# A change to a kernel

A Trainium2 kernel in raw Bass for eight cores. Each change is traced through the code before it is run; then its result is given, and at the end why.

## The inputs

From the reference program:

~~~python
kernel_name = 'mk_hybrid_d1_jaxref_r4_8f8ef9'
~~~

The reference program's inputs, by name, type and shape, before any split over the cores:

~~~text
L0_attn_a_x: float32 [8, 1024, 256]
L0_attn_a_wq: float32 [256, 256]
L0_attn_a_wk: float32 [256, 256]
L0_attn_a_wv: float32 [256, 256]
L0_attn_a_wo: float32 [256, 256]
L0_attn_a_wg1: float32 [256, 128]
L0_attn_a_wg2: float32 [128, 256]
L0_attn_a_norm_w: float32 [256]
L0_attn_b_Wq: float32 [256, 256]
L0_attn_b_bq: float32 [256]
L0_attn_b_Wk: float32 [256, 256]
L0_attn_b_bk: float32 [256]
L0_attn_b_Wv: float32 [256, 256]
L0_attn_b_bv: float32 [256]
L0_attn_b_Wo: float32 [256, 256]
L0_attn_b_bo: float32 [256]
L0_ffn_w_gate: float32 [704, 256]
L0_ffn_w_up: float32 [704, 256]
L0_ffn_w_down: float32 [256, 704]
~~~

## The kernel

This version passes the check below. Parts that the changes do not touch are left out, as marked.

~~~python
import numpy as np
from contextlib import ExitStack
import concourse.bass as bass
from concourse import mybir
F32 = mybir.dt.float32
BF16 = mybir.dt.bfloat16
I32 = mybir.dt.int32
ALU = mybir.AluOpType
ACT = mybir.ActivationFunctionType
AX = mybir.AxisListType
P = 128
D = 256
KD = D // P
INNER = 704
# ... lines 15 to 21 left out
class Sems:
    def __init__(self, nc, ctx, prefix):
        self.nc, self.ctx, self.prefix, self.made = nc, ctx, prefix, {}
    def __getitem__(self, name):
        if name not in self.made:
            self.made[name] = self.ctx.enter_context(self.nc.semaphore(f"{self.prefix}_{name}"))
        return self.made[name]
    def reset(self):
        made = list(self.made.values())
        def share(engine, n):
            for semaphore in made[n::5]:
                engine.sem_clear(semaphore)
        with self.nc.Block() as block:
            @block.sync
            def _(sp):
                share(sp, 0)
            @block.scalar
            def _(act):
                share(act, 1)
            @block.vector
            def _(dve):
                share(dve, 2)
            @block.gpsimd
            def _(pool):
                share(pool, 3)
            @block.tensor
            def _(pe):
                share(pe, 4)
class Quantised:
    def __init__(self, name, made, n, data, scale, inv, magic, out):
        self.name, self.made, self.n, self.data = name, made, n, data
# ... lines 53 to 57 left out
class Quantiser:
    def __init__(self, nc, done, q):
        self.nc, self.done, self.q = nc, done, q
    def largest(self, dve, j):
        q, p = self.q, j % 2
        dve.wait_ge(self.done[q.made], j + 1)
# ... lines 64 to 116 left out
        self.nc, self.x, self.minus_half = nc, mem["x"], mem["minus_half"]
        self.done, self.b = Sems(nc, ctx, tag), buffers
# ... lines 119 to 122 left out
        p, done = j % 2, self.done
# ... lines 124 to 129 left out
        p, done, rstd = j % 2, self.done, self.b["rstd"]
# ... lines 131 to 137 left out
        p, done = j % 2, self.done
# ... lines 139 to 147 left out
def in_slots(slot, first, end, unroll=2):
    for t in range(first, end):
        slot(t, t % unroll)
def ffn_phase(nc, mem, tag, tiles, weights, front, attention=None, stores=(), stored=None):
    HB = INNER // FP4_BLOCK
    HK = -(-INNER // P)
    tail = INNER - (HK - 1) * P
    HALF = INNER // 2
    x = mem["x"]
    with ExitStack() as ctx:
        done = front.done
        def sb(name, shape, dt=F32):
            return ctx.enter_context(nc.sbuf_tensor(f"{tag}_{name}", shape, dt))
        def ps(name, shape, dt=F32):
            return ctx.enter_context(nc.psum_tensor(f"{tag}_{name}", shape, dt))
        def there(j):
            return 0 <= j < tiles
        ident, minus_half = mem["ident"], mem["minus_half"]
# ... lines 166 to 195 left out
        block = phase.enter_context(nc.Block())
        @block.sync
        def _(sp):
            if proj:
                sp.wait_ge(attention["filled"], 2 * 16)
                parts_out(sp, attention, done["p_part2"], 0)
                rows_in(sp, attention, 0)
                parts_out(sp, attention, done["p_part2"], 1)
            for n, (to, source) in enumerate(stores):
                sp.wait_ge(done["x"], tiles * (n + 1) // len(stores))
                sp.dma_start(to, source).then_inc(stored, 16)
            if stores:
                sp.wait_ge(stored, 16 * len(stores))
        @block.vector
        def _(dve):
            V = nc.vector
            def gated(j, p):
                dve.wait_ge(done["silu"], j + 1)
                dve.wait_ge(done["up"], j + 1)
# ... lines 215 to 257 left out
            def slot(t, p):
# ... lines 259 to 262 left out
                for n in range(STAGES):
# ... lines 264 to 267 left out
                    if n == 3 and there(t - 2):
                        j = t - 2
                        dve.wait_ge(done["down"], j + 1)
# ... lines 271 to 295 left out
        def _(pool):
            G = nc.gpsimd
# ... lines 298 to 350 left out
        def _(act):
# ... lines 352 to 357 left out
            def project_qk_out(c):
# ... lines 359 to 361 left out
                A(proj.qk[:, c % 2, :], proj.bank(c, "qk"), ACT.Copy).then_inc(done["p_qk_out"], 1)
# ... lines 363 to 378 left out
            def slot(t, p):
                if there(t + 1):
                    act.wait_ge(done["gate"], t + 2)
# ... lines 382 to 388 left out
                if there(t - 1):
                    act.wait_ge(done["h_turned"], t)
                    if t - 1 >= 2:
                        act.wait_ge(done["down"], t - 2)
# ... lines 393 to 395 left out
                if there(t + 2):
                    act.wait_ge(done["x_turned"], t + 3)
                    if t + 2 >= 2:
                        act.wait_ge(done["up"], t + 1)
# ... lines 400 to 410 left out
        def _(pe):
# ... lines 412 to 432 left out
                    last = nc.tensor.matmul(proj.bank(c, "qk"), proj.xnT[:, k, :], proj.w["qkv"][:, k, 0:2 * D],
                                            start=k == 0, stop=k == KD - 1)
# ... lines 435 to 456 left out
            def slot(t, p):
                if there(t + 1):
# ... lines 459 to 463 left out
                    last.then_inc(done["gate"], 1)
# ... lines 465 to 469 left out
                if there(t - 1):
# ... lines 471 to 473 left out
                    for k in range(HK):
                        rows = tail if k == HK - 1 else P
# ... lines 476 to 478 left out
                if there(t + 2):
# ... lines 480 to 484 left out
                    for k in range(KD):
                        last = nc.tensor.transpose(xT_ps[:, k, :], xq[:, p, k * P:(k + 1) * P],
                                                   ident[:, :])
# ... lines 488 to 490 left out
                if there(t + 1):
                    project(up_ps, wuT, 1 - p, 1).then_inc(done["up"], 1)
# ... lines 493 to 496 left out
                if there(t - 1):
# ... lines 498 to 501 left out
                    for k in range(HK):
                        rows = tail if k == HK - 1 else P
                        last = nc.tensor.matmul(down_ps, hqT[0:rows, 1 - p, k, :],
                                                wdT[0:rows, k, :], start=k == 0, stop=k == HK - 1)
                    last.then_inc(done["down"], 1)
# ... lines 507 to 511 left out
BATCH, CHUNKS = 1, 8
CORES = 8
HEADS_A = 2
STATE_SCALE = (2.0 * P) ** -0.5
PI32 = float(np.float32(3.141592653589793))
PI_1 = 201.0 / 64.0
PI_2 = float(np.round((np.pi - PI_1) * 2.0 ** 22) / 2.0 ** 22)
PI_3 = float(np.pi - PI_1 - PI_2)
# ... lines 520 to 525 stand in the diff
FIRST_TURN_SLOT = CHUNKS - 1
FFN_HK = -(-INNER // P)
WEIGHT_COLS = 2 * FFN_HK * D + KD * INNER
WEIGHT_PIECES = -(-WEIGHT_COLS // WEIGHT_PIECE)
TURN_GROUPS = {FIRST_TURN_SLOT: ([], [0, 1]), FIRST_TURN_SLOT + 1: ([2, 3], [4, 5]),
               FIRST_TURN_SLOT + 2: ([6, 7], [8])}
def weight_groups(held):
    wgT, wuT, wdT = held
    tail = INNER - (FFN_HK - 1) * P
    groups = []
    for t, wT in enumerate((wgT, wuT)):
        for r in range(0, FFN_HK, 2):
            blocks = [((t * FFN_HK + r + e) * D + k * P, P, tail if r + e == FFN_HK - 1 else P)
# ... lines 539 to 541 left out
            else:
                copies = [(P, lambda bank: bank.rearrange("p (k n) -> p k n", k=KD)[:, :, 0:P + tail],
                           wT[:, :, r * P:INNER])]
            groups.append((blocks, copies))
    first = 2 * FFN_HK * D
    for r in range(KD):
        blocks = [(first + r * INNER + k * P, P, P) for k in range(4)]
        groups.append((blocks, [(P, lambda bank: bank.rearrange("p (k n) -> p k n", k=4),
                                 wdT[:, 0:4, r * P:(r + 1) * P])]))
    blocks = [(first + r * INNER + k * P, tail if k == FFN_HK - 1 else P, P) for k in (4, 5) for r in range(KD)]
    groups.append((blocks, [(P, lambda bank: bank[:, 0:D], wdT[:, 4, :]),
                            (tail, lambda bank: bank[0:tail, D:2 * D], wdT[0:tail, 5, :])]))
    return groups
def gla_phase(nc, mem, tag, tiles, w, loads, lent, held, attention, front):
    x = mem["x"]
    H2 = HEADS_A * P
    with ExitStack() as ctx:
        done = Sems(nc, ctx, tag)
        def sb(name, shape, dt=F32):
            return ctx.enter_context(nc.sbuf_tensor(f"{tag}_{name}", shape, dt))
        def ps(name, shape, dt=F32):
            return ctx.enter_context(nc.psum_tensor(f"{tag}_{name}", shape, dt))
# ... lines 564 to 567 left out
        ident, ident_b, minus_half = mem["ident"], mem["ident_b"], mem["minus_half"]
# ... lines 569 to 581 left out
        g1 = sb("g1", [P, DEEP, P])
        gate = sb("gate", [P, DEEP, D])
# ... lines 584 to 600 left out
        state = sb("state", [P, BATCH, HEADS_A, P])
        state_s = sb("state_s", [P, BATCH, HEADS_A, P], BF16)
        turns = sb("turns", [P, BATCH, HEADS_A])
        ones = sb("ones", [P, P])
        minus_one = sb("minus_one", [P, 1])
        mask = sb("mask", [P, NL, HEADS_A, P // 2], I32)
        eye2 = sb("eye2", [P, HEADS_A, P])
# ... lines 608 to 610 left out
        w_magic = spare[:, 2 * WB:2 * WB + 2 * WEIGHT_PIECE].rearrange("p (a n) -> p a n", a=2)
# ... lines 612 to 616 left out
        u_ps = ps("u_ps", [P, 2, HEADS_A, P])
# ... lines 618 to 624 left out
        o_ps = bank6[:, 0, :].rearrange("p (h n) -> p h n", h=HEADS_A)
# ... lines 626 to 629 left out
        diag_ps = score_ps[:, 0, 0:H2].rearrange("p (h n) -> p h n", h=HEADS_A)
        def piece(n):
            first, end = n * WEIGHT_PIECE, min((n + 1) * WEIGHT_PIECE, WEIGHT_COLS)
            return slice(first, end), slice(first // FP4_BLOCK, end // FP4_BLOCK), end - first
# ... lines 634 to 638 left out
        def level_ps(i):
            return score_ps[:, int(i >= LATE), 0:H2 // 2].rearrange("p (h n) -> p h n", h=HEADS_A)
        def halves(ap, L):
            return ap.rearrange("p (b a l) -> p b a l", a=2, l=L)
        def products(p, i):
            n = H2 >> i
            at = 2 * H2 - 2 * n
# ... lines 646 to 667 stand in the diff
            for n, (name, order) in enumerate((("KT", "p h t -> p (h t)"), ("QT", "p a h t -> p (a h t)"))):
                if name == "QT":
                    sp.wait_ge(done["w_turned"], len(groups))
                sp.dma_start(attention[name][ROWS:P].rearrange(order).bitcast(F32),
                             loads["fills"][n]).then_inc(attention["filled"], 16)
            for loaded, count in loads["later_counts"]:
                sp.wait_ge(loaded, count)
        @block.vector
# ... lines 676 to 683 stand in the diff
                    dve.wait_ge(done["xn"], j - DEEP + 1)
                V.bn_aggr(mv[:, p, :], stats[:, p, :]).then_inc(done["moments"], 1)
            def query(j, p):
# ... lines 687 to 689 left out
                V.scalar_tensor_tensor(q0[:, p, :], z_ps[:, 0:2, :].rearrange("p a n -> p (a n)"),
                                       STATE_SCALE, sig[:, p, :], ALU.mult,
# ... lines 692 to 697 stand in the diff
                    last = V.tensor_tensor_scan(turn[:, p, hd, :], sign[:, j % 2, hd * P:(hd + 1) * P],
                                                ones[:, :], turns[:, j % BATCH, hd:hd + 1], ALU.add,
                                                ALU.mult)
                last.then_inc(done["turn"], 1)
            def decays(j, p):
                dve.wait_ge(done["turn"], j + 1)
                V.tensor_copy(turns[:, j % BATCH, :], turn[:, p, :, P - 1]).then_inc(done["turns"], 1)
                dve.wait_ge(done["flip"], j + 1)
                if j >= DEEP:
                    dve.wait_ge(done["state"], j - DEEP + 1)
# ... lines 708 to 721 left out
            def query_level(j, p, i):
# ... lines 723 to 727 left out
                L = LEVELS[i - 1]
                dve.wait_ge(done["scores%d" % (i - 1)], j + 1)
                first = product_pairs(p, i - 1)[:, :, 0].unsqueeze(2).to_broadcast([P, H2 // 2 // L, L])
                second, second_s = (halves(ap[:, p, :], L)[:, :, 1, :] for ap in (qq, qs))
                V.tensor_tensor(second, second, first, ALU.mult)
# ... lines 733 to 738 stand in the diff
            def take_level(j, p, i):
                L = LEVELS[i]
# ... lines 741 to 748 left out
            def gate_output(j, p):
                dve.wait_ge(done["o_sum"], j + 1)
                dve.wait_ge(done["gate"], j + 1)
                if j >= DEEP:
                    dve.wait_ge(done["o_turned"], j - DEEP + 1)
                V.tensor_tensor(o[:, p, :], o_ps.rearrange("p a n -> p (a n)"), gate[:, p, :],
# ... lines 755 to 759 left out
            def next_state(j, p):
                dve.wait_ge(done["state_sums"], j + 1)
                for s, kept in ((0, state), (1, state_s)):
                    for hd in range(HEADS_A):
                        last = V.scalar_tensor_tensor(
                            kept[:, j % BATCH, hd, :], kept[:, j % BATCH, hd, :],
                            products(p, NL)[:, hd:hd + 1], u_ps[:, s, hd, :], ALU.mult, ALU.add)
                last.then_inc(done["state"], 1)
            def add_output(j):
# ... lines 769 to 776 stand in the diff
                dve.wait_ge(done["w_amax"], n + 1)
                b = piece(n)[1]
# ... lines 779 to 792 left out
            def weights_powers(n):
# ... lines 794 to 796 left out
                c, _, size = piece(n)
# ... lines 798 to 824 left out
            def slot(t, p):
# ... lines 826 to 885 left out
                    take_level(t, p, 2)
                weights(t, "rescale")
# ... lines 888 to 893 stand in the diff
            for n, name in enumerate(("mask_q", "mask_k")):
                V.tensor_copy(attention["w"][name][:], loads["score_masks"][:, n, :])
            front.x_rows.rescale(dve, front.READY - 1)
# ... lines 897 to 902 stand in the diff
                G.tensor_tensor(products(p, i), pairs[:, :, 0], pairs[:, :, 1],
                                ALU.mult).then_inc(done["prod%d" % i], 1)
            def key_starts(j, p):
# ... lines 906 to 909 left out
                G.tensor_tensor(ks[:, p, :], kk[:, p, :], delta[:, p, :], ALU.mult).then_inc(done["ks0"], 1)
            def key_level(j, p, i):
                L = LEVELS[i - 1]
                pool.wait_ge(done["scores%d" % (i - 1)], j + 1)
                second = product_pairs(p, i - 1)[:, :, 1].unsqueeze(2).to_broadcast([P, H2 // 2 // L, L])
                first, first_s = (halves(ap[:, p, :], L)[:, :, 0, :] for ap in (kk, ks))
                G.tensor_tensor(first, first, second, ALU.mult)
                G.tensor_tensor(first_s, first_s, second, ALU.mult).then_inc(done["ks%d" % i], 1)
            def minus_root(j, p, name, spread, out, shift, moments):
                pool.wait_ge(done[moments], j + 1)
# ... lines 920 to 925 stand in the diff
                G.tensor_scalar(shift[:, p, :], spread[:, p, 0:1], out[:, p, :], -1.0, ALU.mult,
                                ALU.mult).then_inc(done[name], 1)
# ... lines 928 to 931 left out
            def weights_shift(n):
                pool.wait_ge(done["w_magic"], n + 1)
                c, magic = piece(n)[0], w_magic[:, n % 2, 0:piece(n)[2]]
                G.tensor_tensor(ffn_rows[:, c], ffn_rows[:, c], magic, ALU.add).then_inc(done["w_shifted"], 1)
            def weights_round(n):
                pool.wait_ge(done["w_shifted"], n + 1)
                c, magic = piece(n)[0], w_magic[:, n % 2, 0:piece(n)[2]]
                G.tensor_tensor(ffn_rows[:, c], ffn_rows[:, c], magic, ALU.subtract).then_inc(done["w_rounded"], 1)
            def fill_values():
                G.memset(attention["V"][:], 0.0).then_inc(done["v_filled"], 1)
                pool.wait_ge(done["v_filled"], 1)
                G.memset(attention["V"][:, :, 0:HEADS_B * VW].rearrange(
                    "p c (h n) -> p c h n", n=VW)[:, :, :, DH:DH + 1], 1.0).then_inc(done["v_filled"], 1)
            def slot(t, p):
# ... lines 946 to 982 left out
                for n in PIECES.get(t, ()):
                    weights_shift(n)
# ... lines 985 to 990 stand in the diff
            A = nc.scalar.activation
            def keys_out(j, p):
# ... lines 993 to 1003 left out
            def normalise_output(j, p):
                act.wait_ge(done["orstd"], j + 1)
                A(o[:, p, :], o[:, p, :], ACT.Identity, bias=oshift[:, p, :],
# ... lines 1007 to 1012 stand in the diff
                A(magic, magic, ACT.Copy, bias=ROUND, scale=ROUND).then_inc(done["w_magic"], 1)
            def normed_out(j, p):
                act.wait_ge(done["x_turned"], j + 1)
                if j >= DEEP:
                    act.wait_ge(done["vg"], j - DEEP + 1)
                A(xnT[:, p, :, :], xT_ps, ACT.Copy).then_inc(done["xnT"], 1)
            def gates(j, p):
# ... lines 1020 to 1028 left out
                  ACT.Sigmoid).then_inc(done["sig"], 1)
                act.wait_ge(done["kk"], j + 1)
                if j >= DEEP:
# ... lines 1032 to 1037 stand in the diff
                act.wait_ge(done["sign"], j + 1)
                A(flip[:, p, :], sign[:, j % 2, :], ACT.Square).then_inc(done["turns_sign"], 1)
                act.wait_ge(done["turns_sign"], j + 1)
                A(flip[:, p, :], flip[:, p, :], ACT.Copy, bias=1.0, scale=-2.0).then_inc(done["flip"], 1)
            def values_out(j, p):
                act.wait_ge(done["vg"], j + 1)
                if j >= DEEP:
                    act.wait_ge(done["state_sums"], j - DEEP + 1)
                    act.wait_ge(done["g2"], j - DEEP + 1)
                A(g1[:, p, :], g1_ps, ACT.Copy).then_inc(done["g1"], 1)
# ... lines 1048 to 1050 left out
            def output_gate(j, p):
                act.wait_ge(done["g2"], j + 1)
                if j >= DEEP:
                    act.wait_ge(done["o"], j - DEEP + 1)
                A(gate[:, p, :], g2_ps, ACT.Sigmoid).then_inc(done["gate"], 1)
            def angles(j, p):
                act.wait_ge(done["turn"], j + 1)
                if j >= DEEP:
                    act.wait_ge(done["ks%d" % NL], j - DEEP + 1)
                    act.wait_ge(done["qs%d" % NL], j - DEEP + 1)
                A(delta[:, p, :], turn[:, p, :, :].rearrange("p a n -> p (a n)"), ACT.Copy,
# ... lines 1062 to 1067 stand in the diff
                    last = A(oT[:, p, k, :], oT_ps[:, k, :], ACT.Copy, scale=w["norm"][:, k:k + 1])
                last.then_inc(done["oT"], 1)
            def weights_out(n):
                act.wait_ge(done["w_turned"], n + 1)
                for rows, form, target in groups[n][1]:
# ... lines 1073 to 1107 left out
            in_slots(slot, -2, tiles + 2, DEEP)
        @block.tensor
        def _(pe):
# ... lines 1111 to 1116 stand in the diff
                    last = nc.tensor.transpose(xT_ps[:, k, :], xn[:, p, k * P:(k + 1) * P], ident[:, :])
                last.then_inc(done["x_turned"], 1)
            def diagonal(j, p):
# ... lines 1120 to 1124 left out
                for hd in range(HEADS_A):
                    s = slice(hd * P, (hd + 1) * P)
                    mm(diag_ps[:, hd, :], kk[:, p, s], q0[:, p, s], start=True, stop=False)
                    last = mm(diag_ps[:, hd, :], ks[:, p, s], qd[:, p, s], start=False, stop=True)
                last.then_inc(done["diag"], 1)
            def scores(j, p, i):
                L = LEVELS[i]
# ... lines 1132 to 1138 left out
                for hd in range(HEADS_A):
                    s = slice(hd * P, (hd + 1) * P)
                    out = level_ps(i)[:, hd, :].rearrange("p (b l) -> p b l", l=L)
                    mm(out, kk[:, p, s], halves(qq[:, p, s], L)[:, :, 1, :], start=True, stop=False)
                    last = mm(out, ks[:, p, s], halves(qs[:, p, s], L)[:, :, 1, :], start=False, stop=True)
# ... lines 1144 to 1149 stand in the diff
                    s = slice(hd * P, (hd + 1) * P)
                    nc.tensor.transpose(kT_ps[:, s], kk[:, p, s], ident[:, :])
                    last = nc.tensor.transpose(ksT_ps[:, s], ks[:, p, s], ident_b[:, :])
                last.then_inc(done["k_turned"], 1)
            def outputs(j, p):
# ... lines 1155 to 1157 left out
                if j >= 1:
                    pe.wait_ge(done["oT"], j)
                    pe.wait_ge(done["state"], j)
                for hd in range(HEADS_A):
                    s = slice(hd * P, (hd + 1) * P)
                    mm(o_ps[:, hd, :], att[:, p, hd, :], v[:, p, s], start=True, stop=False)
                    mm(o_ps[:, hd, :], qq[:, p, s], state[:, j % BATCH, hd, :], start=False, stop=False)
                    last = mm(o_ps[:, hd, :], qs[:, p, s], state_s[:, j % BATCH, hd, :], start=False,
                              stop=True)
                last.then_inc(done["o_sum"], 1)
            def state_sums(j, p):
                pe.wait_ge(done["kT"], j + 1)
                pe.wait_ge(done["vb"], j + 1)
                for hd in range(HEADS_A):
                    s = slice(hd * P, (hd + 1) * P)
                    mm(u_ps[:, 0, hd, :], kT[:, p, s], v[:, p, s], start=True, stop=True)
                    last = mm(u_ps[:, 1, hd, :], ksT[:, p, s], vb[:, p, s], start=True, stop=True)
# ... lines 1175 to 1181 stand in the diff
                for n in range(4):
                    for k in range(KD):
                        last = mm(z_ps[:, n, :], w["qk"][:, n // 2, k, (n % 2) * P:(n % 2 + 1) * P],
# ... lines 1185 to 1190 stand in the diff
                    mm(v_ps, xnT[:, p, k, :], w["v"][:, k, :], start=k == 0, stop=k == KD - 1)
                for k in range(KD):
                    last = mm(g1_ps, w["g1"][:, k, :], xnT[:, p, k, :], start=k == 0, stop=k == KD - 1)
                last.then_inc(done["vg"], 1)
            def project_gate(j, p):
                pe.wait_ge(done["v"], j + 1)
                mm(g2_ps, g1[:, p, :], w["g2"][:, :], start=True, stop=True).then_inc(done["g2"], 1)
            def turn_output(j, p):
                pe.wait_ge(done["on"], j + 1)
                for k in range(KD):
                    last = nc.tensor.transpose(oT_ps[:, k, :], o[:, p, k * P:(k + 1) * P], ident[:, :])
# ... lines 1202 to 1208 left out
            def turn_weights(n):
# ... lines 1210 to 1212 left out
                if n == 1:
                    pe.wait_ge(done["gate"], tiles)
                if n >= 2:
                    pe.wait_ge(done["w_moved"], n - 1)
                for at, (first, cols, kept) in enumerate(groups[n][0]):
                    last = nc.tensor.transpose(turn_banks[n % 2][0:cols, at * P:at * P + kept],
                                               ffn_rows[0:kept, first:first + cols], ident[0:kept, 0:kept])
# ... lines 1220 to 1267 left out
HEADS_B, DH = 16, 16
# ... lines 1269 to 1277 left out
QHALF = 512
# ... lines 1279 to 1285 left out
PHASES = [(qh, g) for qh in range(2) for g in range(GROUPS)]
# ... lines 1287 to 1295 left out
EARLY_UNITS = UNITS_END[0] + 3 * len(phase_units(1)) // 4
# ... lines 1297 to 1303 left out
def step_cost(m):
    ph, kt = STEPS[m]
    first = max(0, kt * P - PHASES[ph][0] * QHALF)
    return STEP_WEIGHT * GROUP * (2 * (QHALF - first) + P * (kt * P >= PHASES[ph][0] * QHALF))
def schedule():
    u, first, ends = EARLY_UNITS, [], [0]
# ... lines 1310 to 1350 left out
        self.w, self.done = attention["w"], done
# ... lines 1352 to 1356 left out
        self.qk = sb("p_qk", [P, 2, 2 * D])
# ... lines 1358 to 1383 left out
def rows_in(engine, attention, half):
# ... lines 1385 to 1387 left out
    for a, dst, parts in ((0, attention["QT"][:, half], PARTS_Q),
                          (1, attention["KT"][:, :, tokens], PARTS_K)):
        row = 0
        for first, end in parts:
            rows = (end - first) * DH
# ... lines 1393 to 1396 left out
def attention_phase(nc, mem, tag, attention, front):
    x = mem["x"]
    w, QT, KT, V = (attention[n] for n in ("w", "QT", "KT", "V"))
    with ExitStack() as ctx:
        done = Sems(nc, ctx, tag)
        def sb(name, shape, dt=F32):
            return ctx.enter_context(nc.sbuf_tensor(f"{tag}_{name}", shape, dt))
        def ps(name, shape, dt=F32):
            return ctx.enter_context(nc.psum_tensor(f"{tag}_{name}", shape, dt))
        ident, ident_b = mem["ident"], mem["ident_b"]
# ... lines 1407 to 1430 left out
        block = phase.enter_context(nc.Block())
        @block.sync
        def _(sp):
            for ph, (qh, g) in enumerate(PHASES):
                sp.wait_ge(done["max_rows"], ph + 1)
                sp.dma_start(QT[ROWS:ROWS + 2, qh, g * GROUP:(g + 1) * GROUP, :].rearrange(
                    "s h (i q) -> s (h i) q", q=P), max_rows[:, :]).then_inc(done["max_in"], 16)
        @block.vector
        def _(dve):
# ... lines 1440 to 1502 left out
        def _(pool):
            rows_in(pool, attention, 1)
            for c in range(TILES_B):
                if c == HALF_TILES:
                    for j in range(front.READY):
                        front.deviation(pool, j)
                    for j in range(front.READY):
                        front.x_rows.round_all(pool, j)
                pool.wait_ge(done["x_sum"], c + 1)
                nc.gpsimd.tensor_tensor(x[:, c, :], x[:, c, :], w["bo"][:, :], ALU.add).then_inc(done["x"], 1)
        @block.scalar
        def _(act):
            A = nc.scalar.activation
            def take_half(ph):
                act.wait_ge(done["weighted"], PHASE_STARTS[ph + 1] if ph + 1 < len(PHASES) else len(STEPS))
                if ph > 0:
                    act.wait_ge(done["OT_turned"], ph)
                A(OT[:, :], OT_ps[:, :], ACT.Copy).then_inc(done["OT"], 1)
            def rows_out(ph):
                act.wait_ge(done["max_turned"], ph + 1)
                if ph > 0:
                    act.wait_ge(done["max_in"], 16 * ph)
                A(max_rows[:, :], misc_max, ACT.Copy).then_inc(done["max_rows"], 1)
            def turned_out(c):
                act.wait_ge(done["att_turned"], c + 1)
                if c >= 2:
                    act.wait_ge(done["out"], c - 1)
                A(attT[:, c % 2, :, :], turn_bank(c)[:, 0:D].rearrange("p (k t) -> p k t", t=P),
                  ACT.Copy).then_inc(done["attT"], 1)
            rows_out(0)
            for m, (ph, s) in enumerate(STEPS):
                cs = first_query(m)
                for hh in range(GROUP):
                    if hh == 2 and s == 0 and ph > 0:
                        take_half(ph - 1)
                    act.wait_ge(done["scores"], GROUP * m + hh + 1)
                    if m >= 2:
                        act.wait_ge(done["weighted"], m - 1)
                    A(PT[:, m % 2, hh, cs:QHALF], ST[:, (GROUP * m + hh) % SCORE_RING, cs:QHALF],
                      ACT.Exp, scale=SCALE_B).then_inc(done["exp"], 1)
                if m in MAX_STEPS[1:]:
                    rows_out(MAX_STEPS.index(m, 1))
                if m in OUT_STEPS:
                    turned_out(OUT_STEPS.index(m))
            take_half(len(PHASES) - 1)
            for c in range(HALF_TILES, TILES_B):
                turned_out(c)
        @block.tensor
        def _(pe):
# ... lines 1552 to 1567 left out
            def wait_misc(use, n):
# ... lines 1569 to 1571 left out
            def turn_maxima(ph):
                pe.wait_ge(done["max_parts"], ph + 1)
                wait_misc("max", ph)
                nc.tensor.transpose(misc_max, max_parts[:, :, :].rearrange("p s n -> p (s n)"),
                                    ident_b[:, :]).then_inc(done["max_turned"], 1)
# ... lines 1577 to 1642 left out
            for m, (ph, s) in enumerate(STEPS):
# ... lines 1644 to 1651 left out
                if m in MAX_STEPS[1:]:
                    turn_maxima(MAX_STEPS.index(m, 1))
                if m in OUT_STEPS:
                    turn_output(OUT_STEPS.index(m))
                if m - 1 in OUT_STEPS:
                    project_output(OUT_STEPS.index(m - 1))
# ... lines 1658 to 1674 left out
def hybrid_block(nc, x_in, out, a, b, f, consts):
    HK = -(-INNER // P)
    tail = INNER - (HK - 1) * P
    with ExitStack() as ctx:
        def sb(name, shape, dt=F32):
            return ctx.enter_context(nc.sbuf_tensor(name, shape, dt))
        def sem(name):
            return ctx.enter_context(nc.semaphore(name))
        x = sb("x_all", [P, BATCH * CHUNKS, D])
        mem = {"x": x, "ident": sb("ident", [P, P]), "ident_b": sb("ident_b", [P, P], BF16),
               "minus_half": sb("minus_half", [P, 1])}
# ... lines 1686 to 1693 stand in the diff
            return v.rearrange("(a n) -> a n", a=1).to_broadcast([P, D])
        def wt(name, shape, dt=F32):
            return sb("att_w_" + name, shape, dt)
        att_w = {"qkv": wt("qkv", [P, KD, 3 * D]), "bias": wt("bias", [P, 3 * D]),
                 "cos": wt("cos", [P, TILES_B, DH]), "sin": wt("sin", [P, TILES_B, DH]),
                 "wo": wt("wo", [P, KD, D]), "bo": wt("bo", [P, D]),
                 "mask_q": wt("mask_q", [P, P], BF16), "mask_k": wt("mask_k", [P, P], BF16)}
        attention = {"w": att_w, "QT": sb("att_QT", [P, 2, HEADS_B, QHALF], BF16),
                     "KT": sb("att_KT", [P, HEADS_B, SEQ], BF16),
                     "V": sb("att_V", [P, TILES_B, (HEADS_B - 1) * VW + VCOLS]),
                     "rows_in": [sem("att_rows_in_%d" % half) for half in range(2)], "parts_out": sem("att_parts_out"),
                     "filled": sem("att_filled"),
                     "spread": nc.dram_tensor("att_spread", (2, 3, DH, HEADS_B, SEQ), BF16, kind="Internal").ap()}
        att_loads = [(att_w[n][:], consts[n]) for n in ("cos", "sin")]
        for n, (wm, bm) in enumerate((("Wq", "bq"), ("Wk", "bk"), ("Wv", "bv"))):
            att_loads += [(att_w["qkv"][:, :, n * D:(n + 1) * D], by_rows(b[wm])),
                          (att_w["bias"][:, n * D:(n + 1) * D], to_all(b[bm]))]
        att_loads += [(att_w["wo"][:], by_rows(b["Wo"])), (att_w["bo"][:], to_all(b["bo"]))]
        fronts = front_buffers(lambda name, shape: sb("front_" + name, shape))
        front1 = Front(nc, ctx, "ffn1", mem, fronts)
        with ExitStack() as first_half:
            def early(name, shape):
                return first_half.enter_context(nc.sbuf_tensor(name, list(shape), F32))
            masks = early("masks", [P, 2, P])
# ... lines 1718 to 1760 stand in the diff
        attention["part"] = sb("att_part", [P, 2, 2, 3, KD, QHALF], BF16)
        ffn_phase(nc, mem, "ffn1", CHUNKS, ffn_w, front1, attention)
        front2 = Front(nc, ctx, "ffn2", mem, fronts)
        attention_phase(nc, mem, "att", attention, front2)
        ffn_phase(nc, mem, "ffn2", CHUNKS, ffn_w, front2, None,
                  [(out[c * P:(c + 1) * P, :], x[:, c, :]) for c in range(CHUNKS)], stored)
def shape_constants():
    eye = np.eye(P, dtype=np.float32)
    after = np.triu(np.ones((P, P), np.float32), 1) * MASKED
# ... lines 1770 to 1772 left out
    by_tile = lambda t: np.ascontiguousarray(
# ... lines 1774 to 1776 left out
    return {
        "ident": eye,
        "fills": np.repeat(np.array([[TWO_BF16_ONES], [0.0]], np.float32), HEADS_B * SEQ // 2, axis=1),
        "level_masks": np.ascontiguousarray(np.repeat(levels[:, :, None, :], HEADS_A, axis=2).astype(np.int32)),
        "mask_q": after,
        "mask_k": np.ascontiguousarray(after.T),
        "cos": by_tile(np.repeat(cos, 2, axis=1)),
        "sin": by_tile(np.stack([-sin, sin], axis=-1).reshape(SEQ, DH)),
    }
def kernel(**inputs):
# ... lines 1787 to 1790 left out
    def given(name, array):
        arrays[name] = array
        return nc.dram_tensor(name, array.shape, mybir.dt.from_np(array.dtype), kind="ExternalInput").ap()
# ... lines 1794 to 1798 left out
    x_in = nc.dram_tensor("x", tokens.shape[1:], F32, kind="ExternalInput").ap()
    a = {n: plain("L0_attn_a_" + s) for n, s in (("wq", "wq"), ("wk", "wk"), ("wv", "wv"), ("wo", "wo"),
# ... lines 1801 to 1811 left out
    consts = {n: given("const_" + n, t) for n, t in shape_constants().items()}
# ... lines 1813 to 1817 left out
~~~

## The check

Each version is built for the chip and then run in the instruction-level simulator with its race detector on. The run must end, and the outputs must be finite and agree with the reference within bounds. A version can fail by a data race, a semaphore race, a deadlock, NaN or inf, wrong values, a read of memory that it has not written, or a refusal by the build. The simulator fills memory that was never written with NaN and refuses most reads of bytes that still belong to an earlier tile.

## Change 1, to the kernel above

~~~diff
--- before.py
+++ after.py
@@ -520,6 +520,7 @@
 LEVELS = [1, 2, 4, 8, 16, 32, 64]
 NL = len(LEVELS)
 LATE = 4
+MADE = 7
 DEEP = 3
 WEIGHT_PIECE = 640
 PIECES = {slot: (slot + 1,) for slot in range(-1, 6)}
@@ -646,22 +647,15 @@
             return prod[:, p, at:at + n]
         def product_pairs(p, i):
             return products(p, i).rearrange("p (b a) -> p b a", a=2)
-        with nc.Block() as setup:
-            @setup.gpsimd
-            def _(pool):
-                nc.gpsimd.memset(state[:], 0.0)
-                nc.gpsimd.memset(state_s[:], 0.0)
-                nc.gpsimd.memset(turns[:], 0.0)
-                nc.gpsimd.memset(ones[:], 1.0)
-                nc.gpsimd.memset(minus_one[:], -1.0)
-            @setup.vector
-            def _(dve):
-                for hd in range(HEADS_A):
-                    nc.vector.tensor_copy(eye2[:, hd, :], ident[:, :])
         phase = ctx.enter_context(ExitStack())
         block = phase.enter_context(nc.Block())
         @block.sync
         def _(sp):
+            for dst, src, loaded in loads["first"]:
+                sp.dma_start(dst, src).then_inc(loaded, 16)
+            sp.wait_ge(done["zeroed"], 2)
+            for dst, src, loaded in loads["rows_first"]:
+                sp.dma_start(dst, src).then_inc(loaded, 16)
             sp.dma_start(mask[:], loads["level_masks"]).then_inc(done["mask"], 16)
             for dst, src, loaded in loads["later"]:
                 sp.dma_start(dst, src).then_inc(loaded, 16)
@@ -676,8 +670,8 @@
         def _(dve):
             V = nc.vector
             def statistics(j, p):
-                if j == 0:
-                    dve.wait_ge(loads["x"], 16)
+                if j in loads["x_tiles"]:
+                    dve.wait_ge(loads["x"], 16 * loads["x_tiles"].index(j) + 16)
                 V.bn_stats(stats[:, p, :], x[:, j, :]).then_inc(done["stats"], 1)
                 dve.wait_ge(done["stats"], j + 1)
                 if j >= DEEP:
@@ -692,6 +686,8 @@
                                        ALU.mult).then_inc(done["q0"], 1)
             def running_sums(j, p):
                 dve.wait_ge(done["sign"], j + 1)
+                if j == 0:
+                    dve.wait_ge(done["made"], MADE)
                 if j >= 1:
                     dve.wait_ge(done["turns"], j)
                 for hd in range(HEADS_A):
@@ -733,6 +729,8 @@
                 V.tensor_tensor(second_s, second_s, first, ALU.mult).then_inc(done["qs%d" % i], 1)
             def take_diagonal(j, p):
                 dve.wait_ge(done["diag"], j + 1)
+                if j == 0:
+                    dve.wait_ge(done["eye"], HEADS_A)
                 if j >= DEEP:
                     dve.wait_ge(done["o_sum"], j - DEEP + 1)
                 V.tensor_tensor(att[:, p, :, :], diag_ps, eye2[:, :, :], ALU.mult).then_inc(done["att_diag"], 1)
@@ -769,8 +767,8 @@
                 dve.wait_ge(done["out"], j + 1)
                 V.tensor_tensor(x[:, j, :], x[:, j, :], out_ps, ALU.add).then_inc(done["x"], 1)
             def weights_largest(n):
-                if n == 0:
-                    dve.wait_ge(loads["rows"], 5 * 16)
+                if n in loads["row_counts"]:
+                    dve.wait_ge(loads["rows"], 16 * loads["row_counts"][n])
                 V.tensor_reduce(w_scale[:, piece(n)[1]], weight_blocks(n), AX.X, ALU.max,
                                 apply_absolute_value=True).then_inc(done["w_amax"], 1)
             def weights_scales(n):
@@ -888,6 +886,9 @@
                 if nxt:
                     query_starts(t + 1, p_next)
                     query_level(t + 1, p_next, 0)
+            dve.wait_ge(loads["ident"], 16)
+            for hd in range(HEADS_A):
+                V.tensor_copy(eye2[:, hd, :], ident[:, :]).then_inc(done["eye"], 1)
             in_slots(slot, -2, tiles + 2, DEEP)
             add_output(tiles - 1)
             dve.wait_ge(loads["masks"], 2 * 16)
@@ -897,6 +898,17 @@
         @block.gpsimd
         def _(pool):
             G = nc.gpsimd
+            def constants():
+                for kept in loads["pads"]:
+                    G.memset(kept, 0.0).then_inc(done["zeroed"], 1)
+                G.memset(minus_half[:], -0.5).then_inc(done["made"], 1)
+                G.memset(ones[:], 1.0).then_inc(done["made"], 1)
+                G.memset(minus_one[:], -1.0).then_inc(done["made"], 1)
+                G.memset(turns[:], 0.0).then_inc(done["made"], 1)
+                G.memset(state[:], 0.0).then_inc(done["made"], 1)
+                G.memset(state_s[:], 0.0).then_inc(done["made"], 1)
+                pool.wait_ge(loads["ident"], 16)
+                G.tensor_copy(ident_b[:], ident[:]).then_inc(done["made"], 1)
             def key_products(j, p, i):
                 pool.wait_ge(done["decay" if i == 1 else "prod%d" % (i - 1)], j + 1)
                 pairs = product_pairs(p, i - 1)
@@ -920,6 +932,8 @@
                 G.tensor_scalar(out[:, p, :], spread[:, p, 1:2], EPS, None,
                                 ALU.add).then_inc(done["%s_eps" % name], 1)
                 pool.wait_ge(done["%s_eps" % name], j + 1)
+                if j == 0:
+                    pool.wait_ge(done["made"], MADE)
                 G.tensor_tensor(out[:, p, :], out[:, p, :], minus_half[:, :],
                                 ALU.pow).then_inc(done["%s_root" % name], 1)
                 pool.wait_ge(done["%s_root" % name], j + 1)
@@ -985,6 +999,7 @@
                     weights_round(n)
                 if 0 <= t - tiles < front.READY:
                     front.x_rows.round_all(pool, t - tiles)
+            constants()
             in_slots(slot, -2, tiles + 2, DEEP)
         @block.scalar
         def _(act):
@@ -1007,6 +1022,8 @@
                   scale=orstd[:, p, :]).then_inc(done["on"], 1)
             def weights_roundings(n):
                 act.wait_ge(done["w_power"], n + 1)
+                if n == 0:
+                    act.wait_ge(done["made"], MADE)
                 magic = w_magic[:, n % 2, 0:piece(n)[2]]
                 A(magic, magic, ACT.Relu, bias=minus_one[:, :]).then_inc(done["w_over"], 1)
                 act.wait_ge(done["w_over"], n + 1)
@@ -1032,6 +1049,8 @@
                     act.wait_ge(done["decay"], j - DEEP + 1)
                 A(f[:, p, :], kk[:, p, :], ACT.Copy, bias=1.0, scale=-1.0).then_inc(done["f"], 1)
                 act.wait_ge(done["f"], j + 1)
+                if j == 0:
+                    act.wait_ge(done["made"], MADE)
                 if j >= 2:
                     act.wait_ge(done["turn"], j - 1)
                 A(sign[:, j % 2, :], f[:, p, :], ACT.Sign, bias=minus_half[:, :]).then_inc(done["sign"], 1)
@@ -1062,6 +1081,8 @@
                   scale=PI32).then_inc(done["theta"], 1)
             def output_out(j, p):
                 act.wait_ge(done["o_turned"], j + 1)
+                if j == 0:
+                    act.wait_ge(loads["gla"]["out"], 2 * 16)
                 if j >= DEEP:
                     act.wait_ge(done["out"], j - DEEP + 1)
                 for k in range(KD):
@@ -1111,6 +1132,8 @@
             mm = nc.tensor.matmul
             def turn_x(j, p):
                 pe.wait_ge(done["xn"], j + 1)
+                if j == 0:
+                    pe.wait_ge(loads["ident"], 16)
                 if j >= 5:
                     pe.wait_ge(done["x"], j - 4)
                 for k in range(KD):
@@ -1144,6 +1167,8 @@
                 last.then_inc(done["scores%d" % i], 1)
             def turn_keys(j, p):
                 pe.wait_ge(done["ks%d" % NL], j + 1)
+                if j == 0:
+                    pe.wait_ge(done["made"], MADE)
                 if j >= 1:
                     pe.wait_ge(done["kT"], j)
                 for hd in range(HEADS_A):
@@ -1175,7 +1200,7 @@
                 last.then_inc(done["state_sums"], 1)
             def project_qk(j, p):
                 if j == 0:
-                    pe.wait_ge(loads["gla"], loads["gla_count"])
+                    pe.wait_ge(loads["gla"]["qk"], 2 * 16)
                 pe.wait_ge(done["xnT"], j + 1)
                 if j >= 1:
                     pe.wait_ge(done["q0"], j)
@@ -1185,6 +1210,8 @@
                                   xnT[:, p, k, :], start=k == 0, stop=k == KD - 1)
                 last.then_inc(done["z"], 1)
             def project_v(j, p):
+                if j == 0:
+                    pe.wait_ge(loads["gla"]["vg"], 3 * 16)
                 if j >= 1:
                     pe.wait_ge(done["gate"], j)
                 for k in range(KD):
@@ -1686,8 +1713,8 @@
         ffn_shapes = (("wgT", (P, KD, INNER)), ("wuT", (P, KD, INNER)), ("wdT", (P, HK, D)))
         ffn_w = [sb(n, list(s)) for n, s in ffn_shapes]
         x_loaded, rows_loaded, ident_loaded = sem("x_loaded"), sem("rows_loaded"), sem("ident_loaded")
-        gla_loaded, att_loaded = sem("gla_loaded"), sem("att_loaded")
-        masks_loaded, zeroed, stored = sem("masks_loaded"), sem("zeroed"), sem("stored")
+        gla_loaded = {use: sem("gla_loaded_" + use) for use in ("qk", "vg", "out")}
+        att_loaded, masks_loaded, stored = sem("att_loaded"), sem("masks_loaded"), sem("stored")
         def by_rows(m):
             return m.rearrange("(k p) n -> p k n", p=P)
         def to_all(v):
@@ -1718,43 +1745,34 @@
             w = {"qk": early("gla_w_qk", [P, 2, KD, D]), "v": early("gla_w_v", [P, KD, D]),
                  "g1": early("gla_w_g1", [P, KD, P]), "g2": early("gla_w_g2", [P, D]),
                  "o": early("gla_w_o", [P, KD, D]), "norm": early("gla_w_norm", [P, KD])}
-            gla_loads = [(w["qk"][:, 0], by_rows(a["wq"])), (w["qk"][:, 1], by_rows(a["wk"])),
-                         (w["v"][:], by_rows(a["wv"])), (w["g1"][:], by_rows(a["wg1"])),
-                         (w["g2"][:], a["wg2"]), (w["o"][:], by_rows(a["wo"])), (w["norm"][:], a["norm"])]
+            gla_loads = [(w["qk"][:, 0], by_rows(a["wq"]), "qk"), (w["qk"][:, 1], by_rows(a["wk"]), "qk"),
+                         (w["v"][:], by_rows(a["wv"]), "vg"), (w["g1"][:], by_rows(a["wg1"]), "vg"),
+                         (w["g2"][:], a["wg2"], "vg"), (w["norm"][:], a["norm"], "out"),
+                         (w["o"][:], by_rows(a["wo"]), "out")]
             lent = attention["QT"][:].rearrange("p a h t -> p (a h t)").bitcast(F32)
             rows = lent[:, 0:WEIGHT_COLS]
-            with nc.Block() as block:
-                @block.gpsimd
-                def _(pool):
-                    for t in range(2):
-                        nc.gpsimd.memset(rows[:, t * HK * D + (HK - 1) * D:(t + 1) * HK * D],
-                                         0.0).then_inc(zeroed, 1)
-                    nc.gpsimd.memset(mem["minus_half"][:], -0.5)
-                    pool.wait_ge(ident_loaded, 16)
-                    nc.gpsimd.tensor_copy(mem["ident_b"][:], mem["ident"][:])
-                @block.sync
-                def _(sp):
-                    sp.dma_start(mem["ident"][:], consts["ident"]).then_inc(ident_loaded, 16)
-                    sp.dma_start(x[:, :, :], x_in.rearrange("(c p) d -> p c d", p=P)
-                                 ).then_inc(x_loaded, 16)
-                    for dst, src in gla_loads:
-                        sp.dma_start(dst, src).then_inc(gla_loaded, 16)
-                    sp.wait_ge(ident_loaded, 16)
-                    sp.wait_ge(zeroed, 2)
             full = (HK - 1) * P
-            later = [(rows[:, t * HK * D:(t * HK + HK - 1) * D].rearrange("p (r k) -> p r k", k=D),
-                      m[0:full, :].rearrange("(r p) k -> p r k", p=P), rows_loaded)
-                     for t, m in enumerate((f["gate"], f["up"]))]
-            later += [(rows[:, 2 * HK * D:].rearrange("p (r k) -> p r k", k=INNER), by_rows(f["down"]),
-                       rows_loaded)]
-            later += [(rows[0:tail, (t * HK + HK - 1) * D:(t + 1) * HK * D], m[full:INNER, :], rows_loaded)
-                      for t, m in enumerate((f["gate"], f["up"]))]
+            by_tile = x_in.rearrange("(c p) d -> p c d", p=P)
+            first = [(mem["ident"][:], consts["ident"], ident_loaded), (x[:, 0:2, :], by_tile[:, 0:2, :], x_loaded)]
+            first += [(dst, src, gla_loaded[use]) for dst, src, use in gla_loads[0:5]]
+            weight_rows = []
+            for t, m in enumerate((f["gate"], f["up"])):
+                weight_rows += [(rows[:, t * HK * D:(t * HK + HK - 1) * D].rearrange("p (r k) -> p r k", k=D),
+                                 m[0:full, :].rearrange("(r p) k -> p r k", p=P), rows_loaded),
+                                (rows[0:tail, (t * HK + HK - 1) * D:(t + 1) * HK * D], m[full:INNER, :], rows_loaded)]
+            weight_rows += [(rows[:, 2 * HK * D:].rearrange("p (r k) -> p r k", k=INNER), by_rows(f["down"]),
+                             rows_loaded)]
+            weight_rows.insert(4, (x[:, 2:BATCH * CHUNKS, :], by_tile[:, 2:BATCH * CHUNKS, :], x_loaded))
+            later = [(dst, src, gla_loaded[use]) for dst, src, use in gla_loads[5:]]
             later += [(masks[:, i, :], consts[n], masks_loaded) for i, n in enumerate(("mask_q", "mask_k"))]
             later += [(dst, src, att_loaded) for dst, src in att_loads]
+            row_counts = {0: 2, HK * D // WEIGHT_PIECE: 4, 2 * HK * D // WEIGHT_PIECE: 5}
             loads = {"masks": masks_loaded, "score_masks": masks,
                      "later_counts": [(att_loaded, 16 * len(att_loads))], "x": x_loaded, "rows": rows_loaded,
-                     "gla": gla_loaded, "gla_count": 16 * len(gla_loads),
-                     "level_masks": consts["level_masks"], "later": later,
+                     "gla": gla_loaded, "ident": ident_loaded, "x_tiles": (0, 2), "row_counts": row_counts,
+                     "pads": [rows[:, (t * HK + HK - 1) * D:(t + 1) * HK * D] for t in range(2)],
+                     "level_masks": consts["level_masks"], "first": first, "rows_first": weight_rows,
+                     "later": later,
                      "fills": [consts["fills"][n:n + 1, :].to_broadcast([P - ROWS, HEADS_B * SEQ // 2])
                                for n in range(2)]}
             gla_phase(nc, mem, "gla", BATCH * CHUNKS, w, loads, lent, ffn_w, attention, front1)
~~~

### Trace

1. Hunks in order.
- Adds `MADE = 7`.
- Removes the `setup` block (memsets of `state`, `state_s`, `turns`, `ones`, `minus_one`; copies into `eye2`). SP now issues `loads["first"]`, waits `done["zeroed"]` for 2, then issues `loads["rows_first"]`.
- `statistics`: waits on `loads["x"]` at j = 0 and j = 2.
- `running_sums`: waits `made`. `take_diagonal`: waits `eye`.
- `weights_largest`: partial counts on `loads["rows"]`.
- DVE prologue: builds `eye2`. Pool: new `constants()`, called before its slots.
- `minus_root`, `weights_roundings`, the sign step and `turn_keys`: wait `made`. `turn_x`: waits `ident`.
- `output_out`, `project_qk`, `project_v`: wait on separate `gla` semaphores.
- `hybrid_block`: three `gla_loaded` semaphores; the early block is removed; x is loaded by two DMAs; the five weight-row DMAs are reordered.

2. `made` count. `constants()` increments it for `minus_half`, `ones`, `minus_one`, `turns`, `state`, `state_s` and `ident_b`: seven. `MADE = 7` is the total, so any order of completion gives the same meaning at 7. `zeroed` gets two increments from the two pads, and SP waits for 2, also the total. `eye` gets HEADS_A = 2 increments and the wait is for 2. These three close on their counts.

3. Could the new waits form a cycle? Pool's first wait is `pool.wait_ge(loads["ident"], 16)`, placed after the pad memsets. SP issues the ident DMA first, before its wait on `zeroed`. Pool therefore raises `zeroed` without needing SP beyond issued work, and SP then goes on. DVE's `dve.wait_ge(loads["ident"], 16)` before its slots is met by the same DMA. The ACT wait on `gla["out"]` needs `later`, which SP issues after `rows_first`, with only the `zeroed` wait ahead of them. No cycle.

4. Are the constants made before their first readers?
- `ones` and `turns` are read by the scan in `running_sums`, after the `made` wait at j = 0. `decays` overwrites `turns` on DVE after `turn`, hence later.
- `minus_half` is read in the Sign step and in `minus_root`, both behind `made` at j = 0. Pool's own wait in `minus_root` is met by its earlier instructions, so it cannot block itself.
- `minus_one` is read in `weights_roundings`, behind n == 0.
- `ident_b` is read in `turn_keys`, behind `made`; the `state` reads in `outputs` come later through the chain, `att` and `o_sum` following the keys and scores. The slot order on PE is left out, so the exact line that puts `turn_keys(0)` before `outputs(0)` is not visible. However, `outputs(0)` uses `qq` and `qs`, which descend from the decays that need `running_sums(0)`, itself behind `made`, so `state` is ordered.
- `eye2` is written on DVE and read in `take_diagonal` after `eye` = 2.
- `ident` is read by PE first in `turn_x` after its own wait.

5. Split weight loads. `qk` gets two DMAs and waits 2 * 16; `vg` gets `v`, `g1`, `g2` and waits 3 * 16; `out` gets `norm` and `o` and waits 2 * 16. Each is the full total on its own semaphore. `w["o"]` is used on PE after `oT`, which ACT raises only after the `out` wait. These close.

6. Pad bytes. The pad memsets cover `rows[:, (t * HK + HK - 1) * D:(t + 1) * HK * D]`, and the tail DMAs overwrite partitions 0 to 63 of it (tail = 704 - 640 = 64). SP waits `zeroed` ≥ 2 before those DMAs, so write after write is ordered. The other partitions keep the zeros, and DVE reaches them through the rows semaphore.

7. `x` counts. Two DMAs increment `x_loaded`: `x[:, 0:2, :]` in `first`, and `x[:, 2:BATCH * CHUNKS, :]` inserted at index 4 of `weight_rows`. SP has no wait on `x_loaded` between them; only `sp.wait_ge(done["zeroed"], 2)` stands there, and Pool meets that with memsets that know nothing of x. DVE waits 16 at j = 0 and 32 at j = 2. The question is whether 16 proves that the first DMA landed. Both span 128 partitions, so each uses 16 engines and each engine posts its own +1. With both in flight, a fast engine can post for the second DMA while a slow engine has not posted for the first: for example, 15 from the first and 1 from the second make 16. The Trainium skill's DMA page says exactly this: two DMAs in flight sharing one semaphore let a lower wait pass on the later DMA's early engine completions, and completion is not FIFO per issuing engine. The wait at 16 is then met by different increments, and `V.bn_stats(stats[:, p, :], x[:, j, :])` may read x bytes not yet landed. Nothing printed closes this.

8. `rows` counts. HK * D = 6 * 256 = 1536, and 1536 // 640 = 2; 3072 // 640 = 4. So `row_counts` is {0: 2, 2: 4, 4: 5}. The data needed matches the issue order: piece 2 covers columns 1280 to 1920 and reaches the up rows (DMAs 3 and 4), and piece 4 covers 2560 to 3200 and reaches the down rows (DMA 5). The thresholds are 32, 64 and 80. Only 80 is the total. All five DMAs are issued back to back on SP with one semaphore, so 32 can be met by a mix of increments from gate, up and down DMAs. `weights_largest(0)` then reads gate rows without proof that the two gate DMAs completed. The removed line waited for `5 * 16`, the total, so this ambiguity is new.

9. Could the single SP queue restore the order? Within one SDMA engine a strongly ordered increment follows that engine's earlier writes, but the 16 engines are independent, so a sum across engines does not name a DMA. The queue does not close the waits at 16 and 32. The separate semaphores in step 5 avoid the problem for the GLA weights; `x_loaded` and `rows_loaded` do not have that protection.

10. Legality and space. The new Pool operands are SBUF only (`state_s` and `ident_b` are bf16 SBUF), and no buffer grows. Three `gla` semaphores replace one, and a few `done` names are added. Nothing here points to a build refusal.

11. Weighing. Counts, constants and deadlock checks close. The faults left are the partial waits at 16 on `loads["x"]` and at 32 and 64 on `loads["rows"]`, each able to be met by another DMA's increments. The x wait is met first. They are ambiguous on every schedule where the later DMA is issued without waiting, and the code always allows that. Stale or NaN reads would be only a possible consequence; the forecast is that the race detector reports the semaphore first.

Verdict before the run: it fails with a semaphore race (chance of passing: 10 in 100).

### Result

The version failed with a semaphore race.

~~~text
SemaphoreRace: SP (I-64) increments semaphore 100:x_loaded from 16 to 32 and is not ordered after DVE (I-91)'s wait for it >= 16, which can be met by SP (I-53) (incremented it to 16) and also by this update: on hardware the wait may pass after either.
~~~

## Trying a fix

Step 7 found this fault: on `x_loaded`, the DMA of I-53 raises it to 16, I-64 from 16 to 32, and DVE's I-91 waits for 16. Step 8's partial wait for 32 on `rows_loaded` is the same slip. Each waited group needs its own semaphore, counted to its total.

~~~diff
--- before.py
+++ after.py
@@ -671,6 +671,6 @@
             V = nc.vector
             def statistics(j, p):
-                if j in loads["x_tiles"]:
-                    dve.wait_ge(loads["x"], 16 * loads["x_tiles"].index(j) + 16)
+                if j in loads["x"]:
+                    dve.wait_ge(loads["x"][j], 16)
                 V.bn_stats(stats[:, p, :], x[:, j, :]).then_inc(done["stats"], 1)
                 dve.wait_ge(done["stats"], j + 1)
@@ -768,6 +768,6 @@
                 V.tensor_tensor(x[:, j, :], x[:, j, :], out_ps, ALU.add).then_inc(done["x"], 1)
             def weights_largest(n):
-                if n in loads["row_counts"]:
-                    dve.wait_ge(loads["rows"], 16 * loads["row_counts"][n])
+                if n in loads["rows"]:
+                    dve.wait_ge(*loads["rows"][n])
                 V.tensor_reduce(w_scale[:, piece(n)[1]], weight_blocks(n), AX.X, ALU.max,
                                 apply_absolute_value=True).then_inc(done["w_amax"], 1)
@@ -1713,5 +1713,7 @@
         ffn_shapes = (("wgT", (P, KD, INNER)), ("wuT", (P, KD, INNER)), ("wdT", (P, HK, D)))
         ffn_w = [sb(n, list(s)) for n, s in ffn_shapes]
-        x_loaded, rows_loaded, ident_loaded = sem("x_loaded"), sem("rows_loaded"), sem("ident_loaded")
+        x_loaded = {j: sem("x_loaded_%d" % j) for j in (0, 2)}
+        rows_loaded = {use: sem("rows_loaded_" + use) for use in ("gate", "up", "down")}
+        ident_loaded = sem("ident_loaded")
         gla_loaded = {use: sem("gla_loaded_" + use) for use in ("qk", "vg", "out")}
         att_loaded, masks_loaded, stored = sem("att_loaded"), sem("masks_loaded"), sem("stored")
@@ -1754,21 +1756,23 @@
             full = (HK - 1) * P
             by_tile = x_in.rearrange("(c p) d -> p c d", p=P)
-            first = [(mem["ident"][:], consts["ident"], ident_loaded), (x[:, 0:2, :], by_tile[:, 0:2, :], x_loaded)]
+            first = [(mem["ident"][:], consts["ident"], ident_loaded), (x[:, 0:2, :], by_tile[:, 0:2, :], x_loaded[0])]
             first += [(dst, src, gla_loaded[use]) for dst, src, use in gla_loads[0:5]]
             weight_rows = []
-            for t, m in enumerate((f["gate"], f["up"])):
+            for t, use in enumerate(("gate", "up")):
+                m, loaded = f[use], rows_loaded[use]
                 weight_rows += [(rows[:, t * HK * D:(t * HK + HK - 1) * D].rearrange("p (r k) -> p r k", k=D),
-                                 m[0:full, :].rearrange("(r p) k -> p r k", p=P), rows_loaded),
-                                (rows[0:tail, (t * HK + HK - 1) * D:(t + 1) * HK * D], m[full:INNER, :], rows_loaded)]
+                                 m[0:full, :].rearrange("(r p) k -> p r k", p=P), loaded),
+                                (rows[0:tail, (t * HK + HK - 1) * D:(t + 1) * HK * D], m[full:INNER, :], loaded)]
             weight_rows += [(rows[:, 2 * HK * D:].rearrange("p (r k) -> p r k", k=INNER), by_rows(f["down"]),
-                             rows_loaded)]
-            weight_rows.insert(4, (x[:, 2:BATCH * CHUNKS, :], by_tile[:, 2:BATCH * CHUNKS, :], x_loaded))
+                             rows_loaded["down"])]
+            weight_rows.insert(4, (x[:, 2:BATCH * CHUNKS, :], by_tile[:, 2:BATCH * CHUNKS, :], x_loaded[2]))
             later = [(dst, src, gla_loaded[use]) for dst, src, use in gla_loads[5:]]
             later += [(masks[:, i, :], consts[n], masks_loaded) for i, n in enumerate(("mask_q", "mask_k"))]
             later += [(dst, src, att_loaded) for dst, src in att_loads]
-            row_counts = {0: 2, HK * D // WEIGHT_PIECE: 4, 2 * HK * D // WEIGHT_PIECE: 5}
+            row_waits = {0: (rows_loaded["gate"], 2 * 16), HK * D // WEIGHT_PIECE: (rows_loaded["up"], 2 * 16),
+                         2 * HK * D // WEIGHT_PIECE: (rows_loaded["down"], 16)}
             loads = {"masks": masks_loaded, "score_masks": masks,
-                     "later_counts": [(att_loaded, 16 * len(att_loads))], "x": x_loaded, "rows": rows_loaded,
-                     "gla": gla_loaded, "ident": ident_loaded, "x_tiles": (0, 2), "row_counts": row_counts,
+                     "later_counts": [(att_loaded, 16 * len(att_loads))], "x": x_loaded, "rows": row_waits,
+                     "gla": gla_loaded, "ident": ident_loaded,
                      "pads": [rows[:, (t * HK + HK - 1) * D:(t + 1) * HK * D] for t in range(2)],
                      "level_masks": consts["level_masks"], "first": first, "rows_first": weight_rows,
~~~

The x waits count 16 on two semaphores; the gate, up and down waits count 32, 32 and 16. Each is a full total, so no other DMA can meet one. The DMA order is unchanged and no wait can close a cycle. Three more semaphores are needed, against a limit whose use is not fully printed. A left-out reader of these `loads` entries or a second hidden race remains possible; a pass is likely. Chance of passing: 84 in 100.

The patched version passed the check.

The run confirms that separate semaphores for the x DMAs and the row groups pass the check; the patched version was not run on a chip. The patch cures the fault, keeps the split loads and their issue order, and uses three more semaphores. The `rows_loaded` hunks were not tested alone. "Each waited group needs its own semaphore" is too strong: an SP wait for the first x DMA before the second would also order them.

## Why change 1 failed

The message reports the unordered increment, and the Trainium skill's DMA page describes the hazard. The rule that decides the case is this: a wait below a semaphore's final total proves a landing only if the later increments are ordered after the wait, or after the increments that it counts. Before the change one x DMA met one wait for its full 16, and `dve.wait_ge(loads["rows"], 5 * 16)` was a full total too.

A chip would be exposed too: the DMA page records stale reads on trn2 from such sharing, because early engine completions of the later DMA fill the count. Here `V.bn_stats` could read x rows not yet landed; how often was not measured.

The trace in hindsight. Step 7 decided it, and step 9 rightly refused queue order as a cure.

Step 8's second fault, a wait for 32 on a semaphore with a total of 80, is not in the message, which stops at `x_loaded`. The patched version has neither fault, so no run shows what the detector says of `rows_loaded` alone.

One detail is false. Step 8 says that "All five DMAs are issued back to back on SP", but `weight_rows.insert(4, ...)` puts the second x DMA between the fourth and the fifth. No wait stands there, so the step's conclusion at 32 holds.

To carry over. When one bulk load is split into several DMAs so that consumers can start early, check that every wait below a semaphore's final total has the later DMAs on that semaphore ordered after it, or after the increments that it counts; otherwise add a wait that orders them so, or give each group its own semaphore, waited for at its full count.
